# A change to a kernel

A Trainium2 kernel in Tile for eight cores. Each change is traced through the code before it is run; then its result is given, and at the end why.

## The inputs

From the reference program:

~~~python
kernel_name = 'mk_cond_resid_d2_seqx_r2_7f5997'
_drawn_inputs = setup_float32
def setup_float32(seed: int=0):
    np.random.seed(seed)
    _w = jnp.asarray
    def _rec_inputs():
        import jax
        import jax.numpy as jnp
        _rk = jax.random.key(0)
        x = -0.000125 + 0.9999 * jax.random.normal(jax.random.fold_in(_rk, 1), (8, 512, 512), jnp.float32)
        _lenS = 512 - jax.random.randint(jax.random.fold_in(_rk, 7), (8,), 0, max(1, 512 // 4) + 1, jnp.int32)
        _lenS2 = 512 - jax.random.randint(jax.random.fold_in(_rk, 8), (8,), 0, max(1, 512 // 4) + 1, jnp.int32)
        cond_1024 = 0.00513981 + 1.0024 * jax.random.normal(jax.random.fold_in(_rk, 11), (8, 512), jnp.float32)
        return (x, cond_1024)
    x, cond_1024 = _rec_inputs()
    def _L0_cond_setup():
        import jax, jax.numpy as jnp
        import numpy as np
        IN_FEATURES = 512
        OUT_FEATURES = 512
        BATCH = 32
        SEQ = 512
        EPS = 1e-08
        key = jax.random.key(0)
        k1, k2, k3 = jax.random.split(key, 3)
        Efou = jax.random.normal(k1, (BATCH, SEQ, IN_FEATURES), dtype=jnp.float32)
        y = jax.random.normal(k2, (BATCH, IN_FEATURES), dtype=jnp.float32)
        weight = jax.random.normal(k3, (IN_FEATURES, OUT_FEATURES), dtype=jnp.float32)
        return {'Efou': Efou, 'y': y, 'weight': weight}
    _L0_cond_all = _L0_cond_setup()
    _L0_cond_in = {k: v for k, v in _L0_cond_all.items() if k in ('weight',)}
    del _L0_cond_all
    def _L1_cond_setup():
        import jax, jax.numpy as jnp
        import numpy as np
        EPS = 1e-08
        key = jax.random.key(0)
        ks = jax.random.split(key, 8)
        B, S, D, H = (8, 1024, 512, 512)
        scale = 1.0 / np.sqrt(D)
        return {'input_seq': jax.random.normal(ks[0], (B, S, D), dtype=jnp.float32), 'initial_hidden': jax.random.normal(ks[1], (B, H), dtype=jnp.float32), 'W_f': jax.random.normal(ks[2], (H, D), dtype=jnp.float32) * scale, 'b_f': jnp.zeros((H,), dtype=jnp.float32), 'W_i': jax.random.normal(ks[3], (H, D), dtype=jnp.float32) * scale, 'b_i': jnp.zeros((H,), dtype=jnp.float32), 'W_h': jax.random.normal(ks[4], (H, D), dtype=jnp.float32) * scale, 'b_h': jnp.zeros((H,), dtype=jnp.float32)}
    _L1_cond_all = _L1_cond_setup()
    _L1_cond_in = {k: v for k, v in _L1_cond_all.items() if k in ('W_f', 'b_f', 'W_i', 'b_i', 'W_h', 'b_h')}
    del _L1_cond_all
    return {'x': x, 'cond_1024': cond_1024, 'L0_cond_weight': _L0_cond_in['weight'], 'L1_cond_W_f': _L1_cond_in['W_f'], 'L1_cond_b_f': _L1_cond_in['b_f'], 'L1_cond_W_i': _L1_cond_in['W_i'], 'L1_cond_b_i': _L1_cond_in['b_i'], 'L1_cond_W_h': _L1_cond_in['W_h'], 'L1_cond_b_h': _L1_cond_in['b_h']}
def setup_float32(seed=0):
    import zlib
    import numpy as np
    out = dict(_drawn_inputs(seed))
    spreads = {'L1_cond_b_f': (0.0, 0.8), 'L1_cond_b_i': (0.0, 0.8), 'L1_cond_b_h': (0.0, 0.8)}
    factors = {'L1_cond_W_f': 6.228, 'L1_cond_W_i': 7.557, 'L1_cond_W_h': 4.47}
    for name, (base, spread) in spreads.items():
        noise = np.random.default_rng([zlib.crc32(name.encode()), seed]).standard_normal(out[name].shape)
        drawn = base * np.exp(spread * noise) if base else spread * noise
        out[name] = jnp.asarray(drawn.astype(out[name].dtype))
    for name, factor in factors.items():
        out[name] = (out[name] * factor).astype(out[name].dtype)
    return out
def setup_inputs():
    return {k: jnp.asarray(v).astype(jnp.bfloat16) for k, v in setup_float32(0).items()}
~~~

## The kernel

This version passes the check below.

~~~python
import math
from concourse import mybir
import concourse.bass as bass
from concourse.libnrt import (
    PhysicalAddress,
    get_dma_mask_from_physical,
    logical_to_physical_core_id,
)
ACT = mybir.ActivationFunctionType
OP = mybir.AluOpType
ET = mybir.EngineType
BF = mybir.dt.bfloat16
F32 = mybir.dt.float32
F16 = mybir.dt.float16
GATES = ("L1_cond_W_f", "L1_cond_W_i", "L1_cond_W_h")
EPS = 1e-8
SHIFT = 101
UNIT = 2.0**-SHIFT
BIG = 1e23 * UNIT
SCALE = 2.0**38
P = 128
S = 512
D = 512
HC = 256
NH = D // HC
CORES = 8
DIE = 4
NT = D // P
INV = (2, 3)
FIRST = range(8)
ORDER = (0, 2, 1, 3)
def input_shard_spec():
    b = ("core_a", "core_b", "hbm")
    gate = (("core_a", "core_b"), "hbm")
    return {"x": (b, None, None), "cond_1024": (b, None), **{w: gate for w in GATES}}
def _target(arm):
    base = arm.logical - arm.logical % CORES
    return [
        logical_to_physical_core_id(base + r, arm.node_id_4, trn_type="TRN2")
        for r in range(CORES)
    ]
def _sem(n, rank):
    return 10 + FIRST.index(n) if n in FIRST and rank >= DIE else 2 + n
def _engines(arm, phys, ranks):
    return sum(bin(get_dma_mask_from_physical(phys[r], phys[0])).count("1") for r in ranks)
def kernel(tc, ins, outs):
    nc = tc.nc
    out = outs[0]
    x, cond, W = ins["x"], ins["cond_1024"], ins["L0_cond_weight"]
    gate_w = [ins[w] for w in GATES]
    gate_b = [ins["L1_cond_b_f"], ins["L1_cond_b_i"], ins["L1_cond_b_h"]]
    V, A, G, T = nc.vector, nc.scalar, nc.gpsimd, nc.tensor
    with (
        tc.sbuf_pool(name="sb", bufs=1) as sb,
        tc.tile_pool(name="ps", bufs=1, space=bass.MemoryType.PSUM) as ps,
    ):
        def t(name, shape, dt=BF):
            return sb.tile(shape, dt, name=name)
        def bank(tag, bufs):
            def make(name, shape=(P, 512), dt=F32):
                return ps.tile(list(shape), dt, name=name, tag=tag, bufs=bufs)
            return make
        atile, gtile = bank("a", 4), bank("g", 4)
        crow = t("crow", [NT, P])
        cbn = t("cbn", [P, 3 * NT])
        gn = t("gn", [P, 3, 2 * P])
        xn = t("xn", [P, 4, D])
        wn = t("wn", [P, 4, D])
        xv = x[0].rearrange("(c p) i -> p c i", p=P)
        wv = W.rearrange("(k p) o -> p k o", p=P)
        nc.sync.dma_start(out=xn[:, 0:2], in_=xv[:, 0:2])
        nc.sync.dma_start(out=crow[:], in_=cond.rearrange("u (k q) -> (u k) q", q=P))
        nc.sync.dma_start(out=xn[:, 2:4], in_=xv[:, 2:4])
        for g in range(2):
            nc.sync.dma_start(out=gn[:, g], in_=gate_w[g][:, :])
        for ks in (slice(0, 1), slice(1, 2), slice(2, 4)):
            nc.sync.dma_start(out=wn[:, ks], in_=wv[:, ks])
        def load_b(eng, g):
            eng.dma_start(out=cbn[:, g * NT : (g + 1) * NT], in_=gate_b[g].rearrange("(k q) -> q k", q=P))
        load_b(nc.sync, 0)
        ident = t("ident", [P, P])
        ones = t("ones", [P, 512])
        epsc = t("epsc", [P, 1], F32)
        h0 = t("h0", [P, NT], F32)
        cb = t("cb", [P, 3 * NT], F32)
        nb = t("nb", [P, 3 * NT], F32)
        ys = t("ys", [P, NT], F32)
        mine = [t(f"mine{g}", [P, 2 * P]) for g in range(3)]
        every = [t(f"every{g}", [P, CORES, 2 * P]) for g in range(3)]
        xT = t("xT", [P, 4, S])
        ws = t("ws", [P, 4, D])
        wsq = t("wsq", [P, 4, D])
        dl = t("dl", [P, NT], F32)
        tot = t("tot", [P, 3], F32)
        dd = t("dd", [P, NT], F32)
        x1T = t("x1T", [P, 4, S])
        x1m = t("x1m", [P, 2, S])
        dh0 = t("dh0", [P, NT, P])
        pieces = [(hh, st) for hh in range(NH) for st in range(4)]
        big = [t(f"big{n}", [P, CORES, HC]) for n in range(len(pieces))]
        res = [t(f"res{n}", [P, HC]) for n in range(len(pieces))]
        rT = t("rT", [P, 4, D])
        tri = [t(f"tri{hh}", [P, P]) for hh in range(NH)]
        low = t("low", [P, P])
        pre = [t(f"pre{hh}", [P, 2, S + 1], F32) for hh in range(NH)]
        ep = [t(f"ep{hh}", [P, 2, S]) for hh in range(NH)]
        H = [
            dict(
                ab=t(f"ab{n}", [P, 2, S], BF if n in INV else F32),
                q=t(f"q{n}", [P, S]),
                u=t(f"u{n}", [P, S]),
                w=t(f"w{n}", [P, S], F32),
                sF=t(f"sF{n}", [P, 2, S], F32),
                lgF=t(f"lgF{n}", [P, 2, S], F32),
                pre=pre[n // 2][:, n % 2],
                ar=t(f"ar{n}", [P, S], F32),
                ic=t(f"ic{n}", [P, S]),
                cc=t(f"cc{n}", [P, S]),
                er=t(f"er{n}", [P, S]),
                ep=ep[n // 2][:, n % 2],
                rn=t(f"rn{n}", [P, S]),
            )
            for n in range(NT)
        ]
        with (
            tc.collective(
                replica_groups=[list(range(CORES))],
                shared_outs=[b[:] for b in every + big],
                sems=2 + len(pieces) + len(FIRST) + 1,
            ) as cc,
            tc.manual_schedule(engines={ET.PE, ET.Activation, ET.DVE, ET.Pool}),
        ):
            A.preload_act_table_set("natural_log_exp_and_others")
            G.memset(ident[:], 0.0)
            G.affine_select(out=ident[:], in_=ident[:], compare_op=OP.not_equal, fill=1.0, base=0, pattern=[[-1, P]], channel_multiplier=1)
            V.memset(ones[:], 1.0)
            V.memset(epsc[:], EPS)
            for n in range(NT):
                V.memset(H[n]["pre"][:, 0:1], 0.0)
            V.memset(low[:], SCALE)
            all_k = [ones, low]
            for hh in range(NH):
                G.affine_select(out=tri[hh][:], in_=all_k[hh][:, 0:P], compare_op=OP.is_ge, fill=0.0, base=0, pattern=[[1, P]], channel_multiplier=-1)
            warm = atile("warm")
            def warmup(n):
                for _ in range(n):
                    T.matmul(warm[:], ones[:, 0:P], ones[:], start=True, stop=True)
            xp = [gtile(f"xp{k}", (P, 512), BF) for k in range(4)]
            def x_half(k, cs):
                for c in cs:
                    T.transpose(xp[k][:, c * P : (c + 1) * P], xn[:, c, k * P : (k + 1) * P], ident[:])
            mp = []
            def g_turn(g, make):
                mp.append(make(f"mp{g}", (P, 2 * P), BF))
                for k in range(2):
                    T.transpose(mp[g][:, k * P : (k + 1) * P], gn[:, g, k * P : (k + 1) * P], ident[:])
            def share(g, eng):
                eng(mine[g][:], mp[g][:])
                cc.remote_dma_broadcast_einops(every[g][:], mine[g][:], remote_sem=cc.sems[g // 2], repeat="R p f -> S p R f")
            def scaled(k):
                V.tensor_scalar(ws[:, k], wn[:, k], ys[:, k : k + 1], None, OP.mult)
            warmup(4)
            ccp = atile("ccp", (P, NT), BF)
            T.transpose(ccp[:], crow[:], ident[0:NT, 0:NT])
            V.tensor_scalar(ys[:], ccp[:], 1.0 / math.sqrt(D), None, OP.mult)
            V.tensor_copy(h0[:], ccp[:])
            for k in range(4):
                x_half(k, (0, 1))
            x_half(0, (2, 3))
            A.copy(xT[:, 0, :], xp[0][:])
            x_half(1, (2, 3))
            scaled(0)
            g_turn(0, atile)
            share(0, A.copy)
            for k in (2, 3):
                x_half(k, (2, 3))
            V.tensor_copy(xT[:, 1, :], xp[1][:])
            A.copy(xT[:, 2, :], xp[2][:])
            scaled(1)
            g_turn(1, atile)
            share(1, V.tensor_copy)
            A.activation(wsq[:, 1], wn[:, 1], ACT.Square, scale=ys[:, 1:2])
            V.tensor_copy(xT[:, 3, :], xp[3][:])
            G.tensor_tensor(wsq[:, 0], ws[:, 0], ws[:, 0], OP.mult)
            nc.gpsimd.dma_start(out=gn[:, 2], in_=gate_w[2][:, :])
            for g in (1, 2):
                load_b(nc.gpsimd, g)
            x1p = [atile(f"x1p{o}") for o in range(4)]
            def mix(k, o):
                T.matmul(x1p[o][:], ws[:, k, o * P : (o + 1) * P], xT[:, k, :], start=(k == 0), stop=(k == 3))
            for o in range(4):
                mix(0, o)
            for o in range(4):
                mix(1, o)
            for k in (2, 3):
                scaled(k)
            A.activation(wsq[:, 2], wn[:, 2], ACT.Square, scale=ys[:, 2:3])
            V.tensor_tensor(wsq[:, 3], ws[:, 3], ws[:, 3], OP.mult)
            mix(2, 0)
            vps = gtile("vps")
            for q in range(4):
                for v in range(4):
                    T.matmul(vps[:, v : v + 1], wsq[:, q, v * P : (v + 1) * P], ones[:, 0:1], start=(q == 0 and v == 0), stop=(q == 3 and v == 3))
            mix(3, 0)
            for o in (1, 2, 3):
                mix(2, o)
                mix(3, o)
            A.activation(dl[:], vps[:, 0:NT], ACT.Ln, bias=epsc[:])
            A.activation(dd[:], dl[:], ACT.Exp, scale=-0.5)
            for o in (1, 3):
                A.activation(x1m[:, o // 2], x1p[o][:], ACT.Identity, scale=dd[:, o : o + 1])
            for o in (0, 2):
                V.scalar_tensor_tensor(x1T[:, o], x1p[o][:], dd[:, o : o + 1], xT[:, o], OP.mult, OP.add)
            V.tensor_tensor(x1T[:, 1], x1m[:, 0], xT[:, 1], OP.add)
            def gate(p, g, n, ks):
                for k in ks:
                    w = every[g][:, 2 * n + k // 2, (k % 2) * P : (k % 2 + 1) * P]
                    T.matmul(p[:], w, x1T[:, k], start=(k == ORDER[0]), stop=(k == ORDER[-1]))
            def bias(g, n):
                return cb[:, g * NT + n : g * NT + n + 1]
            def sigmoid(p, g, n):
                A.activation(H[n]["ab"][:, g], p[:], ACT.Sigmoid, bias=bias(g, n))
            def sums(n):
                h = H[n]
                V.scalar_tensor_tensor(h["sF"][:, 0], h["ab"][:, 0], EPS, h["ab"][:, 1], OP.add, OP.add)
                V.scalar_tensor_tensor(h["sF"][:, 1], h["sF"][:, 0], EPS, h["ab"][:, 0], OP.mult, OP.add)
            def exps(p, g, n):
                A.activation(H[n]["ab"][:, g], p[:], ACT.Exp, scale=-1.0, bias=nb[:, g * NT + n : g * NT + n + 1])
            def invert(n):
                ab = H[n]["ab"][:]
                V.tensor_scalar(ab, ab, BIG, UNIT, OP.min, OP.add)
            def widen(n):
                V.tensor_scalar(H[n]["u"][:], H[n]["ab"][:, 1], EPS / UNIT, 1.0, OP.mult, OP.add)
            def product(n):
                V.tensor_tensor(H[n]["q"][:], H[n]["ab"][:, 0], H[n]["u"][:], OP.mult)
            def scale_b(n):
                G.tensor_scalar(H[n]["w"][:], H[n]["ab"][:, 1], 1.0 / EPS, 0.0, OP.mult, OP.add)
            def sum_b(n):
                H[n]["s"] = gtile(f"s{n}")
                T.matmul(H[n]["s"][:], ident[:], H[n]["ab"][:, 1], start=True, stop=False)
            def sum_q(n):
                T.matmul(H[n]["s"][:], ident[:], H[n]["q"][:], start=False, stop=True)
            def sum_F(n):
                G.tensor_tensor(H[n]["sF"][:, 1], H[n]["q"][:], H[n]["w"][:], OP.add)
            def log_s(n):
                A.activation(H[n]["lgF"][:, 0], H[n]["s"][:], ACT.Ln, scale=SCALE, accum_out=tot[:, 0:1] if n == 3 else None)
            def log_F(n):
                A.activation(H[n]["lgF"][:, 1], H[n]["sF"][:, 1], ACT.Ln, scale=EPS * SCALE, accum_out=tot[:, 1:2] if n == 3 else None)
            def sums_pool(n):
                h = H[n]
                V.scalar_tensor_tensor(h["sF"][:, 0], h["ab"][:, 0], EPS, h["ab"][:, 1], OP.add, OP.add)
                G.tensor_scalar(h["w"][:], h["ab"][:, 1], EPS, EPS, OP.add, OP.mult)
                G.tensor_tensor(h["sF"][:, 1], h["ab"][:, 0], h["w"][:], OP.add)
            def logs(n):
                h = H[n]
                A.activation(h["lgF"][:], h["sF"][:], ACT.Ln)
            def prefix(n, lo=0, hi=S):
                h = H[n]
                first = h["pre"][:, lo : lo + 1] if lo else 0.0
                V.tensor_tensor_scan(h["pre"][:, 1 + lo : 1 + hi], h["lgF"][:, 1, lo:hi], h["lgF"][:, 0, lo:hi], first, OP.add, OP.subtract)
            def cand(n):
                h = H[n]
                cp = atile(f"cp{n}")
                gate(cp, 2, n, ORDER)
                return cp
            def cand_dve(n, cp, lo=0, hi=S):
                h = H[n]
                V.scalar_tensor_tensor(h["ic"][:, lo:hi], cp[:, lo:hi], bias(2, n), h["ab"][:, 0 if n in INV else 1, lo:hi], OP.add, OP.mult)
            def cand_act(n, cp, lo=0, hi=S):
                A.activation(H[n]["cc"][:, lo:hi], cp[:, lo:hi], ACT.Identity, bias=bias(2, n))
            def cand_pool(n, lo=0, hi=S):
                h = H[n]
                G.tensor_tensor(h["ic"][:, lo:hi], h["cc"][:, lo:hi], h["ab"][:, 0, lo:hi], OP.mult)
            def argument(n, eng, lo=0, hi=S):
                h = H[n]
                eng.tensor_tensor(h["ar"][:, lo:hi], h["pre"][:, lo:hi], h["lgF"][:, 0, lo:hi], OP.add)
            def decay(n, lo=0, hi=S):
                h = H[n]
                A.activation(h["er"][:, lo:hi], h["ar"][:, lo:hi], ACT.Exp, scale=-1.0, bias=tot[:, 2:3] if n == 3 else h["pre"][:, S : S + 1])
            def weigh(n, lo=0, hi=S):
                h = H[n]
                V.tensor_tensor(h["rn"][:, lo:hi], h["ic"][:, lo:hi], h["er"][:, lo:hi], OP.mult)
            def carry(hh, lo=0, hi=S):
                A.activation(ep[hh][:, :, lo:hi], pre[hh][:, :, 1 + lo : 1 + hi], ACT.Exp)
            ops = {}
            def base(hh, st):
                op = ops[hh, st] = gtile(f"op{hh}{st}", (P, HC))
                for ht in range(2):
                    T.matmul(op[:, ht * P : (ht + 1) * P], x1T[:, 2 * hh + ht, st * P : (st + 1) * P], ident[:], start=(ht == 0), stop=False)
            def carried(hh, st, stop=False):
                op = ops[hh, st]
                for ht in range(2):
                    n = 2 * hh + ht
                    T.matmul(op[:, ht * P : (ht + 1) * P], H[n]["ep"][:, st * P : (st + 1) * P], dh0[:, n], start=False, stop=(stop and ht == 1))
            def head(hh, st):
                base(hh, st)
                carried(hh, st)
            def tail(hh, st, *ks):
                for k in ks or range(st + 1):
                    T.matmul(ops[hh, st][:], (tri[hh] if k == st else all_k[hh])[:, 0:P], rT[:, k, hh * HC : (hh + 1) * HC], start=False, stop=(k == st))
            def place(n):
                hh, st = pieces[n]
                return out[:, st * P : (st + 1) * P, hh * HC : (hh + 1) * HC].rearrange("b p o -> p b o")
            def send(n):
                for arm in tc.SwitchCoreId([ET.Pool], n=512):
                    if arm.logical % CORES == 0:
                        if n == 1:
                            nc.gpsimd.dma_start(out=place(n)[:, 0], in_=res[n][:])
                        continue
                    phys = _target(arm)
                    to = PhysicalAddress.from_phys(phys[0], node_id=arm.node_id_4)
                    rank = arm.logical % CORES
                    cc.remote_dma(
                        big[n][:, rank],
                        res[n][:],
                        remote_sem=cc.sems[_sem(n, rank)],
                        local_sem=cc.sems[-1],
                        pid=to.pnc,
                        routing_id=to.rid,
                        dma_engine_mask=get_dma_mask_from_physical(int(arm) % 128, phys[0]),
                    )
                    if n == len(pieces) - 1:
                        cc.wait_inc(
                            cc.sems[-1],
                            len(pieces) * _engines(arm, phys, [rank]),
                            acquire_for_writing=[r[:] for r in res],
                            block_collective=True,
                        )
            rt = {}
            def banks(hh, *groups):
                for sts in groups:
                    bank = atile(f"rt{hh}{sts[0]}", (P, len(sts), HC), BF)
                    for j, st in enumerate(sts):
                        rt[hh, st] = bank[:, j]
                    rt[hh, sts] = bank[:]
            def turn(hh, *sts):
                for ht in range(2):
                    for st in sts:
                        T.transpose(rt[hh, st][:, ht * P : (ht + 1) * P], H[2 * hh + ht]["rn"][:, st * P : (st + 1) * P], ident[:])
            def turned(hh, st, evac):
                at = slice(st[0], st[-1] + 1) if isinstance(st, tuple) else st
                evac(rT[:, at, hh * HC : (hh + 1) * HC], rt[hh, st])
            def piece(hh, st, eng):
                n = 4 * hh + st
                eng(res[n][:], ops[hh, st][:])
                send(n)
            def gates(n, fn):
                gp = [gtile(f"gp{n}{g}") for g in range(2)]
                for g in range(2):
                    gate(gp[g], g, n, ORDER)
                    if fn:
                        fn(gp[g], g, n)
                return gp
            gp = [gtile(f"gp0{g}") for g in range(2)]
            cc.wait_inc(cc.sems[0], 32, acquire=[every[g][:] for g in range(2)])
            for g in range(2):
                gate(gp[g], g, 0, ORDER[:1])
            g_turn(2, gtile)
            share(2, V.tensor_copy)
            cc.wait_inc(cc.sems[1], 16, acquire=[every[2][:]])
            V.tensor_tensor(x1T[:, 3], x1m[:, 1], xT[:, 3], OP.add)
            for k in ORDER[1:]:
                for g in range(2):
                    gate(gp[g], g, 0, [k])
            V.tensor_copy(cb[:], cbn[:])
            V.tensor_scalar(nb[:], cbn[:], -1.0, -SHIFT * math.log(2.0), OP.mult, OP.add)
            for n in range(NT):
                V.tensor_scalar(dh0[:, n], ident[:], h0[:, n : n + 1], None, OP.mult)
            A.preload_act_table_set("sigmoid_and_others")
            kept = []
            def keep_warm(n):
                kept.append(gtile(f"keep{len(kept)}"))
                for _ in range(n):
                    T.matmul(kept[-1][:], ones[:, 0:P], ones[:], start=True, stop=True)
            for g in range(2):
                sigmoid(gp[g], g, 0)
            sums(0)
            gates(1, sigmoid)
            sums_pool(1)
            A.preload_act_table_set("natural_log_exp_and_others")
            cps = [cand(n) for n in range(2)]
            for n in range(2):
                cand_dve(n, cps[n])
            gp = {n: gates(n, None) for n in INV}
            logs(0)
            logs(1)
            one, two, three, four, rest = (0, P), (P, 2 * P), (2 * P, 3 * P), (3 * P, S), (2 * P, S)
            copy = V.tensor_copy
            prefix(0)
            argument(0, G, *one)
            argument(0, G, P, S)
            for g in range(2):
                exps(gp[2][g], g, 2)
            decay(0, *one)
            prefix(1)
            argument(1, V, *one)
            exps(gp[3][0], 0, 3)
            argument(1, G, P, S)
            decay(1, *one)
            carry(0, *one)
            invert(2)
            scale_b(2)
            weigh(0, *one)
            widen(2)
            weigh(1, *one)
            product(2)
            exps(gp[3][1], 1, 3)
            sum_b(2)
            banks(0, (0,))
            turn(0, 0)
            head(0, 0)
            turned(0, 0, copy)
            sum_F(2)
            tail(0, 0)
            sum_q(2)
            cps.append(atile("cp2"))
            gate(cps[2], 2, 2, ORDER[:2])
            decay(0, P, S)
            invert(3)
            scale_b(3)
            widen(3)
            sum_b(3)
            decay(1, P, S)
            weigh(0, P, S)
            weigh(1, P, S)
            product(3)
            gate(cps[2], 2, 2, ORDER[2:3])
            banks(0, (1,), (2, 3))
            turn(0, 1)
            base(0, 1)
            piece(0, 0, A.copy)
            sum_F(3)
            carry(0, P, 3 * P)
            sum_q(3)
            turned(0, 1, copy)
            turn(0, 2, 3)
            carried(0, 1)
            tail(0, 1)
            turned(0, (2, 3), copy)
            log_s(2)
            log_F(2)
            piece(0, 1, copy)
            prefix(2)
            log_s(3)
            head(0, 2)
            tail(0, 2)
            gate(cps[2], 2, 2, ORDER[3:])
            cps.append(cand(3))
            base(0, 3)
            tail(0, 3, 0, 1, 2)
            log_F(3)
            argument(2, G, *one)
            piece(0, 2, A.copy)
            carry(0, *four)
            carried(0, 3)
            tail(0, 3, 3)
            G.tensor_tensor(tot[:, 2:3], tot[:, 1:2], tot[:, 0:1], OP.subtract)
            for part in (two, three, four):
                argument(2, G, *part)
            prefix(3, *one)
            argument(3, V, *one)
            for n in (3, 2):
                cand_dve(n, cps[n], *one)
            for n in INV:
                decay(n, *one)
            for n in (3, 2):
                weigh(n, *one)
            piece(0, 3, A.copy)
            carry(1, *one)
            prefix(3, *two)
            argument(3, G, *two)
            banks(1, (0,))
            keep_warm(1)
            turn(1, 0)
            head(1, 0)
            turned(1, 0, copy)
            tail(1, 0)
            cand_act(2, cps[2], P, S)
            cand_pool(2, *two)
            cand_dve(3, cps[3], *two)
            prefix(3, *three)
            argument(3, G, *three)
            for n in INV:
                decay(n, *two)
                weigh(n, *two)
            prefix(3, *four)
            piece(1, 0, A.copy)
            carry(1, *two)
            cand_pool(2, *three)
            cand_pool(2, *four)
            keep_warm(1)
            banks(1, (1,), (2,), (3,))
            turn(1, 1)
            head(1, 1)
            tail(1, 1, 0)
            turned(1, 1, copy)
            cand_dve(3, cps[3], *three)
            tail(1, 1, 1)
            for n in INV:
                decay(n, *three)
            piece(1, 1, A.copy)
            for n in INV:
                weigh(n, *three)
            argument(3, V, *four)
            cand_dve(3, cps[3], *four)
            base(1, 2)
            tail(1, 2, 0, 1)
            turn(1, 2)
            base(1, 3)
            tail(1, 3, 0, 1)
            carry(1, *three)
            turned(1, 2, copy)
            carried(1, 2)
            tail(1, 2, 2)
            tail(1, 3, 2)
            for n in INV:
                decay(n, *four)
                weigh(n, *four)
            piece(1, 2, A.copy)
            carry(1, *four)
            turn(1, 3)
            carried(1, 3)
            turned(1, 3, copy)
            tail(1, 3, 3)
            piece(1, 3, A.copy)
            for arm in tc.SwitchCoreId([ET.Pool, ET.SP], n=512):
                if arm.logical % CORES:
                    continue
                phys = _target(arm)
                for n in range(len(pieces)):
                    view = place(n)
                    if n != 1:
                        nc.sync.dma_start(out=view[:, 0], in_=res[n][:])
                    for ranks in (range(1, DIE), range(DIE, CORES)) if n in FIRST else (range(1, CORES),):
                        lo, hi = ranks[0], ranks[-1] + 1
                        cc.wait_inc(cc.sems[_sem(n, lo)], _engines(arm, phys, ranks), acquire=[big[n][:, lo:hi]])
                        nc.sync.dma_start(out=view[:, lo:hi], in_=big[n][:, lo:hi])
~~~

## The check

Each version is built for the chip and then run in the instruction-level simulator with its race detector on. The run must end, and the outputs must be finite and agree with the reference within bounds. A version can fail by a data race, a semaphore race, a deadlock, NaN or inf, wrong values, a read of memory that it has not written, or a refusal by the build. The simulator fills memory that was never written with NaN and refuses most reads of bytes that still belong to an earlier tile. Tile gives a tile its slot at its first write; tiles of one tag take their slots in the order in which the code first writes them, while other ready work may be reordered; a deadlock over slots is found when the kernel is built. The race detector takes semaphore waits and drains, with what follows from them, as order. Queue order serves between TensorE's matmuls and transposes, except in the row-tile case below; on another engine it does not order a compute instruction's write after an earlier compute instruction's read, whatever the distance. It also counts as data races, when nothing orders them, two engines on one PSUM bank and 32-partition quadrant, reads included; two matmuls from different row tiles of one tiling mode into one bank and quadrant; and two Pool instructions in which different Q7 cores both read or both write the same 16 partitions, the cores being counted from each operand's start partition. A wait on an engine's compute instruction covers its earlier compute instructions. Most reads of SBUF or PSUM bytes last written under another tensor's name are refused, padding included.

## Change 1, to the kernel above

~~~diff
--- before.py
+++ after.py
@@ -91,7 +91,7 @@
         ws = t("ws", [P, 4, D])
         wsq = t("wsq", [P, 4, D])
         dl = t("dl", [P, NT], F32)
-        tot = t("tot", [P, 3], F32)
+        tot = t("tot", [P, 2, 3], F32)
         dd = t("dd", [P, NT], F32)
         x1T = t("x1T", [P, 4, S])
         x1m = t("x1m", [P, 2, S])
@@ -243,9 +243,9 @@
             def sum_F(n):
                 G.tensor_tensor(H[n]["sF"][:, 1], H[n]["q"][:], H[n]["w"][:], OP.add)
             def log_s(n):
-                A.activation(H[n]["lgF"][:, 0], H[n]["s"][:], ACT.Ln, scale=SCALE, accum_out=tot[:, 0:1] if n == 3 else None)
+                A.activation(H[n]["lgF"][:, 0], H[n]["s"][:], ACT.Ln, scale=SCALE, accum_out=tot[:, n - 2, 0:1])
             def log_F(n):
-                A.activation(H[n]["lgF"][:, 1], H[n]["sF"][:, 1], ACT.Ln, scale=EPS * SCALE, accum_out=tot[:, 1:2] if n == 3 else None)
+                A.activation(H[n]["lgF"][:, 1], H[n]["sF"][:, 1], ACT.Ln, scale=EPS * SCALE, accum_out=tot[:, n - 2, 1:2])
             def sums_pool(n):
                 h = H[n]
                 V.scalar_tensor_tensor(h["sF"][:, 0], h["ab"][:, 0], EPS, h["ab"][:, 1], OP.add, OP.add)
@@ -276,10 +276,12 @@
                 eng.tensor_tensor(h["ar"][:, lo:hi], h["pre"][:, lo:hi], h["lgF"][:, 0, lo:hi], OP.add)
             def decay(n, lo=0, hi=S):
                 h = H[n]
-                A.activation(h["er"][:, lo:hi], h["ar"][:, lo:hi], ACT.Exp, scale=-1.0, bias=tot[:, 2:3] if n == 3 else h["pre"][:, S : S + 1])
+                A.activation(h["er"][:, lo:hi], h["ar"][:, lo:hi], ACT.Exp, scale=-1.0, bias=tot[:, n - 2, 2:3] if n in INV else h["pre"][:, S : S + 1])
             def weigh(n, lo=0, hi=S):
                 h = H[n]
                 V.tensor_tensor(h["rn"][:, lo:hi], h["ic"][:, lo:hi], h["er"][:, lo:hi], OP.mult)
+            def total(n):
+                G.tensor_tensor(tot[:, n - 2, 2:3], tot[:, n - 2, 1:2], tot[:, n - 2, 0:1], OP.subtract)
             def carry(hh, lo=0, hi=S):
                 A.activation(ep[hh][:, :, lo:hi], pre[hh][:, :, 1 + lo : 1 + hi], ACT.Exp)
             ops = {}
@@ -431,34 +433,38 @@
             piece(0, 0, A.copy)
             sum_F(3)
             carry(0, P, 3 * P)
-            sum_q(3)
             turned(0, 1, copy)
-            turn(0, 2, 3)
             carried(0, 1)
             tail(0, 1)
-            turned(0, (2, 3), copy)
+            sum_q(3)
+            turn(0, 2, 3)
             log_s(2)
             log_F(2)
             piece(0, 1, copy)
-            prefix(2)
+            turned(0, (2, 3), copy)
             log_s(3)
             head(0, 2)
+            gate(cps[2], 2, 2, ORDER[3:])
             tail(0, 2)
-            gate(cps[2], 2, 2, ORDER[3:])
+            prefix(2, *one)
+            argument(2, G, *one)
+            total(2)
+            prefix(2, *two)
             cps.append(cand(3))
             base(0, 3)
             tail(0, 3, 0, 1, 2)
             log_F(3)
-            argument(2, G, *one)
             piece(0, 2, A.copy)
             carry(0, *four)
             carried(0, 3)
             tail(0, 3, 3)
-            G.tensor_tensor(tot[:, 2:3], tot[:, 1:2], tot[:, 0:1], OP.subtract)
-            for part in (two, three, four):
-                argument(2, G, *part)
+            total(3)
+            argument(2, G, *two)
             prefix(3, *one)
             argument(3, V, *one)
+            prefix(2, *rest)
+            for part in (three, four):
+                argument(2, G, *part)
             for n in (3, 2):
                 cand_dve(n, cps[n], *one)
             for n in INV:
~~~

### Trace

1. Hunks in order.
 - `tot` goes from [P,3] to [P,2,3] F32: 24 bytes per partition instead of 12.
 - `log_s` and `log_F` always pass `accum_out`, to `tot[:, n - 2, 0:1]` and `tot[:, n - 2, 1:2]`.
 - `decay` takes its bias from `tot[:, n - 2, 2:3]` for n in (2, 3). New `total(n)` is a Pool subtract on `tot`.
 - Schedule: `sum_q(3)` and `turn(0, 2, 3)` move after `tail(0, 1)`. `turned(0, (2, 3), copy)` moves after `piece(0, 1, copy)`. The last `gate(cps[2], ...)` moves before `tail(0, 2)`. `prefix(2)` is split into one, two and rest, the `argument(2, ...)` calls are spread out, and `total(2)` and `total(3)` replace the single subtract.
 - Tags touched: "g" (s3, op01, op02, op03) and "a" (rt01, rt0(2,3), cp2, cp3). No semaphore is touched by name.

2. Indices of `tot`. n=2 uses row 0 and n=3 row 1. `log_s` and `log_F` are called only with 2 and 3, so `n - 2` is never negative there. In `decay`, the expression `tot[:, n - 2, 2:3] if n in INV else h["pre"][:, S : S + 1]` evaluates the index only for 2 and 3. Each slice is [P,1] F32 at a multiple of 4 bytes, legal as a per-partition bias. The Pool subtract has all operands in SBUF, starting at partition 0, so each core keeps its own 16 partitions.

3. Is every byte of `tot` written before it is read? Row 0: `log_s(2)` writes column 0, `log_F(2)` column 1, then `total(2)` reads both and writes column 2. Row 1: `log_s(3)`, `log_F(3)`, then `total(3)`, which stands after `log_F(3)`. `decay(2, *one)` and `decay(3, *one)` come later still. All accesses go through the tile `tot`, so the cross-engine order is derived from the access history.

4. Is the value the same for n=2? The scan computes state + lgF[1] − lgF[0], so `pre[S]` is ΣlgF[1] − ΣlgF[0]. `total(2)` forms column 1 minus column 0, where column 1 is the accumulation of `log_F` and column 0 that of `log_s`: the same quantity and sign. Could one Ln's sum leak into the next, since four accumulating activations now run in a row? Before, `log_s(3)` and `log_F(3)` already ran as two accumulating activations whose sums had to be separate for their difference to be right; nothing now carries a seed either.

5. Does rounding hurt? Each log is about ln(2·2^-101·2^38), near −43, so a sum over 512 is about −22000, where an fp32 step is about 0.002. Accumulated rounding of perhaps 0.01 shifts the exponent and scales `er` by about 1 percent per channel. `er` is stored as bf16, itself stepping by about 0.4 percent. n=3 already takes this subtraction of two accumulated sums, with the same scales. The question stays as a small residual risk, not a fault.

6. Split scan. `prefix(2, *one)`: lo=0, initial 0.0, writes pre[1:129]. `prefix(2, *two)`: initial pre[128:129], just written, writes pre[129:257]. `prefix(2, *rest)`: `rest = (2 * P, S)`, initial pre[256:257], writes pre[257:513]. Columns 1 to 512 are covered once. The Trainium skill's vector page warns that the DRAIN after every DVE op does not make same-engine read-after-write safe; here the initial operand is a read of the same tile, so a semaphore is generated for it.

7. Readers of `pre` for n=2. `argument(2, G, *one)` reads pre[0:128]; column 0 comes from the early memset. `argument(2, G, *two)` reads pre[128:256], after both first parts. Parts three and four read pre[256:512] and follow `prefix(2, *rest)` in code. `carry(1, *one)` reads pre[1:129] of n=2 and n=3, both written by then; `carry(1, *two)` reads up to 257. The last carry reads up to 513, after `prefix(3, *four)`. No read precedes its write in code.

8. Deadlock among the fixed queues. PE: base(0,1), carried(0,1), tail(0,1), sum_q(3), turn(0,2,3), head(0,2), gate cp2, tail(0,2), cand(3), base(0,3). ACT: piece(0,0), carry(0,P,3P), log_s(2), log_F(2), log_s(3), log_F(3), piece(0,2). DVE: turned(0,1), piece(0,1), turned(0,(2,3)), prefix(2,one), prefix(2,two), prefix(3,one). Pool: sum_F(3), send 1, argument(2,one), total(2), send 2, total(3), argument(2,two).
 - tail(0,1) needs turned(0,1), which needs only turn(0,1). carried(0,1) needs the ACT carry, which stands before log_s(3).
 - log_s(3) needs sum_q(3), behind tail(0,1); nothing ahead of sum_q(3) needs log_s(3).
 - piece(0,1) needs tail(0,1); turned(0,(2,3)) needs turn(0,2,3), whose PE predecessors wait for no later DVE item.
 - tail(0,2) needs turned(0,(2,3)), which stands before any prefix. prefix(2,one) needs log_F(2), which needs sum_F(2), early on Pool.
 Every edge points backward in code, so no cycle forms.

9. Slots. Tag "g" first writes stay s2, op00, s3, op01, op02, op03. At head(0,2) the four slots may hold s2, op00, s3 and op01; op00 is freed by piece(0,0) and s2 by log_s(2), neither depending on head(0,2). For op03 another is freed by log_s(2), log_s(3) or piece(0,1), also behind no later PE item. Tag "a" keeps cp0, cp1, rt00, cp2, rt01, rt0(2,3), cp3. The slot for cp3 can come from rt00 or rt01, both evacuated before. No wait closes on itself.

10. Accumulation groups. `sum_b(3)` opens s3 with start, and the delayed `sum_q(3)` adds with start=False in the same bank. The intervening starts go to other tiles, and two live tiles never share a bank; the Trainium skill's PSUM page says first_mm clears only the bank holding its output. cp2 likewise receives its last k in its own bank; tail(0,2) writes op02. The group sums are unaffected.

11. DVE moves: turned(0,(2,3)) writes rT rows 2 to 3, before tail(0,2) and tail(0,3) read them. `carried(0, 1)` still follows `carry(0, P, 3 * P)`. Space grows at most one padding unit.

12. Forecast: no ordering, slot or coverage fault emerged. The riskiest new access is `decay(2)` reading `tot[:, 0, 2:3]`; it closes by `total(2)`, placed after both accumulating logs and before the first decay. Remaining doubt is the rounding in step 5.

Verdict before the run: it passes the check (chance of passing: 88 in 100).

### Result

The version passed the check.

## Why change 1 passed

A near version read memory that it had not written, or went out of bounds:

~~~text
concourse.bass_interp.WorkerFailure: Worker process crashed during simulation: 1 (exit code 1), 2 (exit code 1), 3 (exit code 1), 4 (exit code 1), 5 (exit code 1), 6 (exit code 1), 7 (exit code 1), 8 (exit code 1)
Worker 1 raised RuntimeError: Attempt to read data for sbuf tensor pre1_157 (id: 54) accessed memory that's partially uninitialized
(The other workers' errors are in this exception's `raised`, and on stderr.)
~~~

From that version to this one:

~~~diff
--- before.py
+++ after.py
@@ -460,9 +460,10 @@
             tail(0, 3, 3)
             total(3)
-            for part in (two, three, four):
-                argument(2, G, *part)
+            argument(2, G, *two)
             prefix(3, *one)
             argument(3, V, *one)
             prefix(2, *rest)
+            for part in (three, four):
+                argument(2, G, *part)
             for n in (3, 2):
                 cand_dve(n, cps[n], *one)
~~~

The riskiest place is the split scan of `pre` for n=2. The slices are `one` = (0, 128), `two` = (128, 256) and `rest` = (256, 512). `prefix` writes one column higher than its slice, so `prefix(2, *one)` and `prefix(2, *two)` fill columns 1 to 256; column 0 comes from the early memset. `argument(2, G, *two)` reads columns 128 to 255, all filled.

`three` reads columns 256 to 383, of which only 256 is filled before `prefix(2, *rest)`. This version calls `argument` for `three` and `four` after `prefix(2, *rest)`, which fills columns 257 to 512. Tile derives its wait from earlier writes, so code order decides.

The near version looped over `two`, `three` and `four` before `prefix(2, *rest)`. Its message, "sbuf tensor pre1_157 ... partially uninitialized", fits: `pre1` holds n=2 and n=3, and `argument(3, V, *one)` follows `prefix(3, *one)`. The reading call is likely `argument(2, G, *three)`, with 127 of its 128 columns unwritten; the message does not name it.

The decay of n=2 formerly took its bias from `pre` column 512, the scan's end. It now reads `tot[:, n - 2, 2:3]`, which `total(2)` writes after `log_s(2)` and `log_F(2)`. The deciding rule, write before read in code order, comes from the code and the message.

The trace in hindsight. Steps 6 and 7 decided it: columns 1 to 512 of `pre` are written once, and parts three and four are read after `prefix(2, *rest)`. Step 12 named `decay(2)` reading `tot` as the riskiest access, while the near run failed on `pre`, whose reads step 7 had closed. Step 4 closed the question of one Ln's sum leaking into the next by pointing to the two accumulating activations already in the passing kernel; no printed line states that reset. Step 5's rounding of "perhaps 0.01" is an estimate. The pass settles both within the simulator's bounds; neither was run on a chip.

To carry over. When a scan is split into parts and its consumers are moved between them, compare each consumer's column range with the columns written so far, counting the one-column offset of the scan's output.
